# A change to a kernel

A Trainium2 kernel in raw Bass. Each change is traced through the code before it is run; then its result is given, and at the end why.

## The inputs

From the reference program:

~~~python
kernel_name = 'mk_gps_d1_gnn_r8_a14c37'
~~~

The reference program's inputs, by name, type and shape:

~~~text
x: float32 [1250, 768]
src: int32 [40000]
dst: int32 [40000]
L0_gnn_W1: float32 [768, 1024]
L0_gnn_a_src1: float32 [4, 256]
L0_gnn_a_dst1: float32 [4, 256]
L0_gnn_b1: float32 [1024]
L0_gnn_g1: float32 [1024]
L0_gnn_be1: float32 [1024]
L0_gnn_Wr1: float32 [768, 1024]
L0_gnn_br1: float32 [1024]
L0_gnn_W2: float32 [1024, 768]
L0_gnn_a_src2: float32 [1, 768]
L0_gnn_a_dst2: float32 [1, 768]
L0_gnn_b2: float32 [768]
L0_gnn_g2: float32 [768]
L0_gnn_be2: float32 [768]
L0_gnn_Wr2: float32 [1024, 768]
L0_gnn_br2: float32 [768]
L0_mix_W_qkv: float32 [768, 2304]
L0_mix_b_qkv: float32 [2304]
L0_mix_W_out: float32 [768, 768]
L0_mix_b_out: float32 [768]
L0_ffn_gate_w: float32 [768, 4]
L0_ffn_gate_b: float32 [4]
L0_ffn_gate_center: float32 [4]
L0_ffn_w1: float32 [4, 768, 384]
L0_ffn_b1: float32 [4, 384]
L0_ffn_w2: float32 [4, 384, 768]
L0_ffn_b2: float32 [4, 768]
~~~

## The kernel

This version passes the check below. Parts that the changes do not touch are left out, as marked.

~~~python
from contextlib import ExitStack
import concourse.bass as bass
from concourse import mybir
F32 = mybir.dt.float32
BF16 = mybir.dt.bfloat16
U16 = mybir.dt.uint16
I32 = mybir.dt.int32
ALU = mybir.AluOpType
ACT = mybir.ActivationFunctionType
AX_X = mybir.AxisListType.X
NEG = -1.0e30
KB = 256
N, D = 1250, 768
R = 125
T = N // R
KD = D // 128
HEADS, HID = 4, 256
# ... lines 18 to 20 left out
CH = 125
QC = 4
QUADS = EDGES // (CH * QC)
WW = 50
WINDOWS = N // WW
# ... lines 26 to 31 stand in the diff
MIX_EPS = 1e-6
class Shared:
    pass
class Chain:
    def __init__(self, eng, s):
        self.eng, self.sem, self.count = eng, s, 0
    def __call__(self, ins):
        self.count += 1
        ins.then_inc(self.sem, 1)
        self.eng.wait_ge(self.sem, self.count)
def area(m, kb, words, parts=128):
    return m.arena[0:parts, int(kb * KB):int(kb * KB) + words]
def rows_of(v, n=R):
    return v.rearrange("(o n) -> o n", o=1).broadcast_to([n, v.shape[0]])
# ... lines 46 to 49 left out
def moments(dve, link, stats, t, src, mv, done):
# ... lines 51 to 53 left out
    dve.bn_stats(stats[0:R, t % 2, 0:6], src[:, 0:half]).then_inc(link.sem, 1)
# ... lines 55 to 57 left out
def mixer_phase(nc, m, io):
    X = area(m, 0, T * D, R).rearrange("p (t c) -> p t c", t=T)
    QT = area(m, 30, KD * N).rearrange("p (k n) -> p k n", k=KD)
    K = area(m, 60, T * D, R).rearrange("p (t c) -> p t c", t=T)
    V = area(m, 120, T * D, R).rearrange("p (t c) -> p t c", t=T)
    W_SLOT = [area(m, 150 + 9 * i, KD * 384).rearrange("p (k c) -> p k c", k=KD) for i in range(2)]
    XN = [area(m, 168 + 3 * i, D, R) for i in range(2)]
    KVB = area(m, 168, KD * 256).rearrange("p (k a c) -> p k a c", k=KD, a=2)
    BROW = area(m, 174, 2 * D, R)
    BO = area(m, 180, D, R)
    TM = [area(m, 183 + 2 * i, 500) for i in range(2)]
    BD = area(m, 187, 128)
    BQ = area(m, 187.5, KD)
    XNT, ps = m.XNT, m.ps
    x_in, w_in = m.sems("x_in", T), m.sems("w_qkv_in", 2)
    b_in, const_ok = m.sem("b_in"), m.sem("const_ok")
    mv_ok, sd_ok, xn_ok, xt_ok, xnt_ok, xb_ok = (m.sem(s) for s in ("mv_ok", "sd_ok", "xn_ok", "xt_ok", "xnt_ok", "xb_ok"))
    prod_ok, prod_out, min_ok, exp_ok, phi_ok = (m.sem(s) for s in ("prod_ok", "prod_out", "min_ok", "exp_ok", "phi_ok"))
    kv_ok, kvb_ok, y_ok, yt_ok, o_ok, o_out, res_out = (
        m.sem(s) for s in ("kv_ok", "kvb_ok", "y_ok", "yt_ok", "o_ok", "o_out", "res_out"))
    dve_own = m.sem("dve_own1")
    UNITS = ([("q", s, (i, j)) for s in range(2) for i in range(3) for j in range(3)]
# ... lines 80 to 83 left out
    def unit_out(u):
        kind, s, at = UNITS[u]
# ... lines 86 to 89 left out
    with nc.Block() as block:
        @block.sync
        def _(sp):
# ... lines 93 to 96 left out
            sp.dma_start(BROW, rows_of(io.b_qkv[D:3 * D])).then_inc(b_in, 16)
            sp.dma_start(BO, rows_of(io.b_out)).then_inc(b_in, 16)
            with nc.allow_non_contiguous_dma(reason="768 words, once"):
                sp.dma_start(BQ, io.b_qkv[0:D].rearrange("(k p) -> p k", p=128)).then_inc(b_in, 16)
# ... lines 101 to 109 left out
        def _(pool):
            pool.memset(m.ident[:], 0.0).then_inc(const_ok, 1)
            pool.memset(m.ones[:], 1.0).then_inc(const_ok, 1)
# ... lines 113 to 115 left out
            pool.affine_select(out=m.ident[:], in_=m.ident[:], compare_op=ALU.not_equal, fill=1.0, base=0,
                               pattern=[[-1, 128]], channel_multiplier=1).then_inc(const_ok, 1)
# ... lines 118 to 122 left out
            pool.wait_ge(b_in, 48)
            for t in range(T):
                pool.wait_ge(xn_ok, t + 1)
                pool.tensor_tensor(X[:, t, :], X[:, t, :], BO, ALU.add).then_inc(xb_ok, 1)
# ... lines 127 to 134 left out
        def _(act):
            def copy_xt(t):
                for j in range(2):
                    act.wait_ge(xt_ok, 2 * t + j + 1)
# ... lines 139 to 141 left out
            for t in range(T):
                act.wait_ge(mv_ok, t + 1)
                act.activation(m.sd[0:R, t:t + 1], m.mv[0:R, t, 1:2], ACT.Sqrt, bias=m.eps[0:R, :]).then_inc(sd_ok, 1)
# ... lines 145 to 153 left out
        def _(dve):
            link = Chain(dve, dve_own)
            def normalise(t):
                dve.wait_ge(sd_ok, t + 1)
                link(dve.reciprocal(m.rstd[0:R, t:t + 1], m.sd[0:R, t:t + 1]))
                if t >= 2:
                    dve.wait_ge(xt_ok, 2 * (t - 1))
                dve.tensor_scalar(XN[t % 2], X[:, t, :], m.mv[0:R, t, 0:1], m.rstd[0:R, t:t + 1],
                                  ALU.subtract, ALU.mult).then_inc(xn_ok, 1)
# ... lines 163 to 168 left out
            dve.wait_ge(b_in, 48)
            def finish_phi(u):
# ... lines 171 to 173 left out
                dve.scalar_tensor_tensor(out=z, in0=z, scalar=0.0, in1=tm, op0=ALU.max, op1=ALU.add).then_inc(phi_ok, 1)
# ... lines 175 to 198 left out
            for u in range(2 * T):
                s, t = divmod(u, T)
                dve.wait_ge(o_ok, u + 1)
                part = X[:, t, 384 * s:384 * s + 384]
                dve.tensor_tensor(part, ps[0:R, 4 + u % 4, 0:384], part, ALU.add).then_inc(o_out, 1)
        @block.tensor
        def _(pe):
            pe.wait_ge(const_ok, 7)
            for t in range(T):
                pe.wait_ge(xn_ok, t + 1)
                for j in range(2):
                    if t >= 2:
                        pe.wait_ge(xnt_ok, 2 * (t - 2) + j + 1)
                    for k in range(3):
                        tr = pe.transpose(ps[:, 2 * (t % 2) + j, R * k:R * k + R],
# ... lines 214 to 216 left out
            for u, (kind, s, at) in enumerate(UNITS):
# ... lines 218 to 222 left out
                for k in range(KD):
# ... lines 224 to 228 left out
                    mm = pe.matmul(ps[0:p, u % 4, 0:w], a, b, start=k == 0, stop=k == KD - 1)
# ... lines 230 to 232 left out
            for j in range(KD):
# ... lines 234 to 238 left out
                for t in range(T):
                    mm = pe.matmul(ps[:, 4 + j % 2, 128:256], K[:, t, c], m.ones[0:R, :], start=t == 0, stop=t == T - 1)
# ... lines 241 to 249 left out
            for u in range(2 * T):
# ... lines 251 to 254 left out
                for k in range(KD):
                    mm = pe.matmul(ps[0:R, 4 + u % 4, 0:384], QT[:, k, R * t:R * t + R], W_SLOT[s][:, k, :],
                                   start=k == 0, stop=k == KD - 1)
                mm.then_inc(o_ok, 1)
class Graph:
# ... lines 260 to 286 left out
        self.hot_ok, self.hot_free, self.count_ok, self.c_ok, self.cb_ok, self.mask_ps, self.mask_ok = (
            m.sem(s) for s in ("hot_ok", "hot_free", "count_ok", "c_ok", "cb_ok", "gmask_ps", "gmask_ok"))
# ... lines 289 to 301 left out
    def pool_constants(self, pool):
        ok = self.const_ok
        pool.iota(self.WSTART, [[WW, WINDOWS]], base=0, channel_multiplier=0, allow_small_or_imprecise_dtypes=True).then_inc(ok, 1)
        pool.iota(self.QIDX, [[1, 2]], base=0, channel_multiplier=1, allow_small_or_imprecise_dtypes=True).then_inc(ok, 1)
# ... lines 306 to 309 left out
        pool.affine_select(out=self.DIAG, in_=self.DIAG, compare_op=ALU.not_equal, fill=1.0, base=-self.SHIFT,
                           pattern=[[1, self.DIAG.shape[1]]], channel_multiplier=-T).then_inc(ok, 1)
        pool.tensor_copy(self.IDB, self.m.ident[0:R, 0:R]).then_inc(ok, 1)
    def dve_keys(self, dve, link):
        EF, EA, EK, KEYS, LOHI, ps = self.EF, self.EA, self.EK, self.KEYS, self.LOHI, self.m.ps
# ... lines 315 to 342 left out
        link(dve.scalar_tensor_tensor(out=LOHI[:, 1:2], in0=LOHI[:, 0:1], scalar=1.0, in1=LOHI[:, 1:2],
                                      op0=ALU.add, op1=ALU.max))
# ... lines 345 to 358 left out
    def dve_window(self, dve, w):
        first, end = self.bounds_of(dve, w)
        with dve.Fori(first, end) as q:
            dve.reg_add(self.dve_quad, self.dve_quad, 1)
            dve.wait_ge(self.hot_free, self.dve_quad)
            off = dve.snap(self.dve_slot, min_val=0, max_val=512 * (RING - 1))
# ... lines 365 to 370 left out
    def pe_keys(self, pe):
        ps, ident, KEYS = self.m.ps, self.m.ident, self.KEYS
# ... lines 373 to 376 left out
    def pe_edges(self, pe):
        ps, ident = self.m.ps, self.m.ident
        for a in range(2):
            pe.wait_ge(self.ek_ok, a + 1)
            for k in range(QC):
                tr = pe.transpose(ps[0:CH, 2 + a, QUADS * k:QUADS * (k + 1)], self.EK[:, a, CH * k:CH * (k + 1)],
# ... lines 383 to 392 left out
    def pe_window(self, pe, w):
# ... lines 394 to 404 left out
        with pe.Fori(first, end) as q:
            off = pe.snap(self.pe_slot, min_val=0, max_val=512 * (RING - 1))
            for k in range(QC):
                pe.reg_add(self.pe_chunk, self.pe_chunk, 1)
                pe.wait_ge(self.hot_ok, self.pe_chunk)
                mm = pe.matmul(out, self.b_slot(off, k), self.key_slot(off, k), start=False, stop=False)
# ... lines 411 to 414 left out
    def pe_turn(self, pe, pair):
        pe.wait_ge(self.cb_ok, self.PER * (pair + 1))
        for half in range(2):
            for i, (t0, n) in enumerate(self.ROUNDS):
# ... lines 419 to 421 left out
                for t in range(n):
                    mm = pe.matmul(self.m.ps[0:R, 6 + at % 2, R * t:R * t + R],
# ... lines 424 to 441 left out
class Attention:
    def __init__(self, m, name, heads, width, XL, kb):
# ... lines 444 to 451 left out
        sm = area(m, kb + 19.5, 128, R)
# ... lines 453 to 456 left out
        sem = {s: m.sem(f"{name}_{s}") for s in ("score_ok", "dg_ok", "spread_ok", "asb_ok", "max_ok", "lre_ok",
# ... lines 458 to 515 left out
    def act(self, act):
        m = self.m
        def lrelu(g, t):
# ... lines 519 to 522 left out
            act.activation(self.WK[at % 4][:, 0:R * n], m.ps[0:R, 4 + 2 * (g % 2), 0:R * n], ACT.Relu,
                           bias=m.AS8[:, h, t:t + 1], scale=0.8).then_inc(self.lre_ok, 1)
# ... lines 525 to 542 left out
        link(dve.tensor_tensor_reduce(out=self.JUNK, in0=self.ASB, in1=self.m.MT[:, t, :], scale=1.0, scalar=2 * NEG,
                                      op0=ALU.subtract, op1=ALU.max, accum_out=self.MX[:, t:t + 1]))
    def dve_maxima(self, dve, link, h):
        link(dve.tensor_tensor(self.Z, self.MX, self.m.AD[:, h, :], ALU.add))
        link(dve.scalar_tensor_tensor(out=self.M, in0=self.Z, scalar=0.2, in1=self.Z, op0=ALU.mult, op1=ALU.max))
# ... lines 548 to 590 left out
    def pe(self, pe):
# ... lines 592 to 594 left out
        for g in range(self.ngroups):
# ... lines 596 to 599 left out
            for i in range(n):
# ... lines 601 to 603 left out
                for b in range(self.nb):
                    c, w = (0, self.width + 1) if self.nb == 1 else ((0, 384), (384, 385))[b]
                    bank = (tile % 2) * self.nb + b
                    for t in range(T):
                        if i == 0 and b == 0:
                            pe.wait_ge(self.p_ok, T * g + t + 1)
                        mm = pe.matmul(m.ps[0:R, bank, 0:w], self.P[g % 2][:, t, R * i:R * i + R],
# ... lines 611 to 614 left out
def gat1_phase(nc, m, io):
    XL = area(m, 130, HEADS * T * (HID + 1), R).rearrange("p (h t c) -> p h t c", h=HEADS, t=T)
    H = area(m, 90, T * HC, R).rearrange("p (t c) -> p t c", t=T)
    W_SLOT = [area(m, 60 + 6 * i, KD * HID).rearrange("p (k c) -> p k c", k=KD) for i in range(2)]
# ... lines 619 to 621 left out
    XNT, ps = m.XNT, m.ps
# ... lines 623 to 625 left out
    prod_ok, prod_out, r1_out, own = m.sem("prod1_ok"), m.sem("prod1_out"), m.sems("r1_out", 2), m.sem("dve_own3")
    UNITS = [(s, t) for s in range(2 * HEADS) for t in range(T)]
# ... lines 628 to 644 left out
    with nc.Block() as block:
        @block.sync
        def _(sp):
# ... lines 648 to 652 left out
            for i in range(2 * HEADS):
# ... lines 654 to 659 left out
                if i == 0:
                    sp.dma_start(A_ROWS[:, 0:HC], rows_of(io.a_src1.rearrange("h c -> (h c)"))).then_inc(a_in, 16)
                    sp.dma_start(A_ROWS[:, HC:2 * HC], rows_of(io.a_dst1.rearrange("h c -> (h c)"))).then_inc(a_in, 16)
# ... lines 663 to 673 left out
        def _(act):
            def copy_unit(u):
                s, t = UNITS[u]
                act.wait_ge(prod_ok, u + 1)
                if s < HEADS:
                    act.copy(XL[:, s, t, 0:HID], ps[0:R, u % 2, 0:HID]).then_inc(prod_out, 1)
                else:
                    if u >= T * HEADS + 2:
                        act.wait_ge(r1_out[u % 2], 16 * ((u - T * HEADS) // 2))
                    act.copy(ST[u % 2], ps[0:R, u % 2, 0:HID]).then_inc(prod_out, 1)
# ... lines 684 to 695 left out
        def _(dve):
            link = Chain(dve, own)
            def scores(u):
# ... lines 699 to 704 left out
                if t == T - 1:
                    dve.tensor_scalar(m.AS8[:, h, :], m.AS[:, h, :], 0.8, None, ALU.mult)
                    dve.tensor_scalar(m.AS2[:, h, :], m.AS[:, h, :], 0.2, None, ALU.mult).then_inc(att.score_ok, 1)
# ... lines 708 to 719 left out
            dve.wait_ge(graph.mask_ok, 3 * T)
            def finish(tile):
# ... lines 722 to 725 left out
                dve.tensor_scalar(H[:, t, HID * h:HID * (h + 1)], ps[0:R, tile % 2, 0:HID], att.DEN[:, 1:2], None,
                                  ALU.mult).then_inc(att.agg_out, 1)
            att.dve(dve, link, finish)
        @block.tensor
        def _(pe):
            def unit(u):
# ... lines 732 to 735 left out
                for k in range(KD):
                    mm = pe.matmul(ps[0:R, u % 2, 0:HID], XNT[:, k, R * t:R * t + R], W_SLOT[s % 2][:, k, :],
                                   start=k == 0, stop=k == KD - 1)
                mm.then_inc(prod_ok, 1)
            graph.pe_start(pe)
            for kind, i in STEPS:
                if kind == "unit":
                    unit(i)
                elif kind == "keys":
                    graph.pe_keys(pe)
                elif kind == "edges":
                    graph.pe_edges(pe)
                elif kind == "window":
                    graph.pe_window(pe, i)
                elif kind == "turn":
                    graph.pe_turn(pe, i)
                elif kind == "scores":
# ... lines 753 to 757 left out
def gat2_phase(nc, m, io):
    H = area(m, 90, T * HC, R).rearrange("p (t c) -> p t c", t=T)
    H1T = area(m, 130, KH * N).rearrange("p (k n) -> p k n", k=KH)
    ROWS = area(m, 50, 4 * HC, R)
    R1 = [area(m, 66 + 4 * i, HC, R) for i in range(2)]
    WC = 256
    NS = D // WC
    W_SLOT = [area(m, 74 + 8 * i, KH * WC).rearrange("p (k c) -> p k c", k=KH) for i in range(2)]
    ST = [area(m, 201.5 + i, WC, R) for i in range(2)]
    XL = area(m, 171, T * (D + 1), R).rearrange("p (t c) -> p t c", t=T)
# ... lines 768 to 774 stand in the diff
        m.sem(s) for s in ("hb_ok", "rb_ok", "mv1_ok", "sd1_ok", "h1_ok", "ht_ok", "h1t_ok"))
    prod_ok, prod_out, r2_out, own = m.sem("prod2_ok"), m.sem("prod2_out"), m.sems("r2_out", 2), m.sem("dve_own4")
    UNITS = [(s, t) for s in range(2 * NS) for t in range(T)]
    def row(i):
        return ROWS[:, HC * i:HC * (i + 1)]
    with nc.Block() as block:
        @block.sync
        def _(sp):
            for i, v in enumerate((io.b1, io.g1, io.be1, io.br1)):
                sp.dma_start(row(i), rows_of(v)).then_inc(row_in, 16)
            for i in range(2):
                sp.dma_start(W_SLOT[i], slab_of(io.W2, WC * i, WC)).then_inc(w_in[i], 16)
            for t in range(T):
# ... lines 788 to 793 stand in the diff
            def store_r2(i):
                for u in range(T * i, T * (i + 1)):
                    sp.wait_ge(prod_out, T * NS + u + 1)
                    sp.dma_start(m.r2_d[u % T * R:(u % T + 1) * R, WC * i:WC * (i + 1)], ST[u % 2]).then_inc(r2_out[u % 2], 16)
            for i in range(2, 2 * NS):
                if i - 2 >= NS:
                    store_r2(i - 2 - NS)
                sp.wait_ge(prod_ok, T * (i - 1))
                w = io.W2 if i < NS else io.Wr2
# ... lines 803 to 812 stand in the diff
                pool.tensor_tensor(H[:, t, :], H[:, t, :], row(0), ALU.add).then_inc(hb_ok, 1)
                pool.wait_ge(r1_in[t % 2], 16 * (t // 2 + 1))
                pool.tensor_tensor(R1[t % 2], R1[t % 2], row(3), ALU.add).then_inc(rb_ok, 1)
            pool.wait_ge(ht_ok, 2 * T)
            att.pool(pool)
        @block.scalar
        def _(act):
            def copy_h1(t):
                for j in range(2):
                    act.wait_ge(ht_ok, 2 * t + j + 1)
                    act.copy(H1T[:, 4 * j:4 * j + 4, R * t:R * t + R],
                             ps[:, 2 + 2 * (t % 2) + j, 0:4 * R].rearrange("p (k n) -> p k n", k=4)).then_inc(h1t_ok, 1)
            def deviation(t):
                act.wait_ge(mv_ok, t + 1)
                act.activation(m.sd[0:R, t:t + 1], m.mv[0:R, t, 1:2], ACT.Sqrt, bias=m.eps[0:R, :]).then_inc(sd_ok, 1)
            def projections():
                for u, (s, t) in enumerate(UNITS):
# ... lines 830 to 841 left out
                    if s < NS:
                        act.copy(XL[:, t, WC * s:WC * (s + 1)], ps[0:R, u % 2, 0:WC]).then_inc(prod_out, 1)
                    else:
                        if u >= T * NS + 2:
                            act.wait_ge(r2_out[u % 2], 16 * ((u - T * NS) // 2))
                        act.copy(ST[u % 2], ps[0:R, u % 2, 0:WC]).then_inc(prod_out, 1)
# ... lines 848 to 850 left out
        def _(dve):
            link = Chain(dve, own)
            dve.wait_ge(row_in, 64)
            def rest(t):
# ... lines 855 to 861 left out
                dve.scalar_tensor_tensor(out=h, in0=h, scalar=0.0, in1=R1[t % 2], op0=ALU.max, op1=ALU.add).then_inc(h1_ok, 1)
# ... lines 863 to 869 left out
            for t in range(T):
                dve.wait_ge(prod_out, T * (NS - 1) + t + 1)
                for i, col in ((0, m.AS), (1, m.AD)):
                    link(dve.tensor_tensor_reduce(out=TJ, in0=XL[:, t, 0:D], in1=A_ROWS[:, D * i:D * (i + 1)], scale=1.0,
                                                  scalar=0.0, op0=ALU.mult, op1=ALU.add, accum_out=col[:, 0, t:t + 1]))
            dve.tensor_scalar(m.AS8[:, 0, :], m.AS[:, 0, :], 0.8, None, ALU.mult)
            dve.tensor_scalar(m.AS2[:, 0, :], m.AS[:, 0, :], 0.2, None, ALU.mult).then_inc(att.score_ok, 1)
            def finish(t):
                b = 2 * (t % 2)
                dve.wait_ge(att.agg_ok, t + 1)
                link(dve.tensor_scalar(att.DEN[:, 0:1], ps[0:R, b + 1, 384:385], 1e-16, None, ALU.add))
                link(dve.reciprocal(att.DEN[:, 1:2], att.DEN[:, 0:1]))
                dve.tensor_scalar(H2[:, t, :].rearrange("p (j c) -> p j c", j=2), ps[0:R, b:b + 2, 0:384], att.DEN[:, 1:2],
                                  None, ALU.mult).then_inc(att.agg_out, 1)
            att.dve(dve, link, finish)
        @block.tensor
        def _(pe):
            def turn_h1(t):
                pe.wait_ge(h1_ok, t + 1)
                for j in range(2):
                    if t >= 2:
                        pe.wait_ge(h1t_ok, 2 * (t - 2) + j + 1)
                    for k in range(4):
                        tr = pe.transpose(ps[:, 2 + 2 * (t % 2) + j, R * k:R * k + R],
                                          H[:, t, (4 * j + k) * 128:(4 * j + k + 1) * 128], m.ident[0:R, 0:R])
                    tr.then_inc(ht_ok, 1)
            for u, (s, t) in enumerate(UNITS):
# ... lines 897 to 907 left out
                for k in range(KH):
                    mm = pe.matmul(ps[0:R, u % 2, 0:WC], H1T[:, k, R * t:R * t + R], W_SLOT[s % 2][:, k, :],
                                   start=k == 0, stop=k == KH - 1)
                mm.then_inc(prod_ok, 1)
            pe.wait_ge(prod_out, len(UNITS))
            pe.wait_ge(ones_ok, 1)
# ... lines 914 to 947 stand in the diff
        @block.sync
# ... lines 949 to 979 stand in the diff
                pool.tensor_tensor(H2[:, t, :], H2[:, t, :], row(0), ALU.add).then_inc(hb_ok, 1)
                pool.wait_ge(p_in[t % 2], 32 * (t // 2 + 1))
# ... lines 982 to 1018 stand in the diff
                link(dve.reciprocal(m.rstd[0:R, t:t + 1], m.sd[0:R, t:t + 1]))
                link(dve.tensor_scalar(h, h, m.mv[0:R, t, 0:1], m.rstd[0:R, t:t + 1], ALU.subtract, ALU.mult))
                link(dve.tensor_tensor(h, h, row(1), ALU.mult))
                dve.wait_ge(rr_ok, 2 * t + 3)
                dve.tensor_tensor(X1[:, t, :], h, R2[t % 2], ALU.add).then_inc(x1_ok, 1)
                dve.wait_ge(x1_ok, t + 1)
                moments(dve, link, m.wstats, t, X1[:, t, :], m.mw, mw_ok)
# ... lines 1026 to 1034 stand in the diff
                    dve.wait_ge(hb_ok, t + 1)
                    moments(dve, link, m.stats, t, H2[:, t, :], m.mv, mv_ok)
                if 1 <= t <= T:
# ... lines 1038 to 1071 stand in the diff
                    if t >= 2:
# ... lines 1073 to 1119 stand in the diff
        def sem(name):
            return ctx.enter_context(nc.semaphore(name))
        def sb(name, shape):
            return ctx.enter_context(nc.sbuf_tensor(name, shape, F32))
        m = Shared()
        m.nc = nc
        m.sem, m.sems = sem, lambda name, n: [sem(f"{name}{i}") for i in range(n)]
        m.arena = sb("arena", [128, 205 * KB])
        m.ident, m.ones, m.eps = sb("ident", [128, 128]), sb("ones", [128, 128]), sb("eps", [128, 1])
        m.stats, m.wstats = sb("stats", [128, 2, 12]), sb("wstats", [128, 2, 12])
        m.mv, m.sd, m.rstd = sb("mv", [128, T, 2]), sb("sd", [128, T]), sb("rstd", [128, T])
        m.mw, m.sw, m.rw = sb("mw", [128, T, 2]), sb("sw", [128, T]), sb("rw", [128, T])
        m.AS, m.AD, m.AS2, m.AS8 = (sb(s, [R, HEADS, T]) for s in ("scores_src", "scores_dst", "src_02", "src_08"))
        m.ps = ctx.enter_context(nc.psum_tensor("ps", [128, 8, 512], F32))
        m.XNT = area(m, 90, KD * N).rearrange("p (k n) -> p k n", k=KD)
        m.C = area(m, 0, T * N // 2, R).bitcast(U16).rearrange("p (t n) -> p t n", t=T)
# ... lines 1136 to 1141 stand in the diff
        io.W1, io.a_src1, io.a_dst1 = args["L0_gnn_W1"], args["L0_gnn_a_src1"], args["L0_gnn_a_dst1"]
        io.b1, io.g1, io.be1 = args["L0_gnn_b1"], args["L0_gnn_g1"], args["L0_gnn_be1"]
        io.Wr1, io.br1, io.W2 = args["L0_gnn_Wr1"], args["L0_gnn_br1"], args["L0_gnn_W2"]
        io.a_src2, io.a_dst2, io.b2 = args["L0_gnn_a_src2"], args["L0_gnn_a_dst2"], args["L0_gnn_b2"]
        io.g2, io.be2, io.Wr2 = args["L0_gnn_g2"], args["L0_gnn_be2"], args["L0_gnn_Wr2"]
        io.br2, io.W_qkv, io.b_qkv = args["L0_gnn_br2"], args["L0_mix_W_qkv"], args["L0_mix_b_qkv"]
        io.W_out, io.b_out, io.gate_w = args["L0_mix_W_out"], args["L0_mix_b_out"], args["L0_ffn_gate_w"]
        io.gate_b, io.gate_center, io.w1 = args["L0_ffn_gate_b"], args["L0_ffn_gate_center"], args["L0_ffn_w1"]
        io.fb1, io.w2, io.fb2 = args["L0_ffn_b1"], args["L0_ffn_w2"], args["L0_ffn_b2"]
        io.out = out
# ... lines 1152 to 1155 left out
def kernel(**inputs):
# ... lines 1157 to 1162 left out
    for name in inputs:
        a = _np.ascontiguousarray(inputs[name])
        arrays[f"in_{name}_dram"] = a
        args[name] = nc.dram_tensor(f"in_{name}_dram", a.shape, _mybir.dt.from_np(a.dtype), kind="ExternalInput").ap()
    out = nc.dram_tensor("out_0_dram", (N, D), F32, kind="ExternalOutput").ap()
# ... lines 1168 to 1170 left out
~~~

## The check

Each version is built for the chip and then run in the instruction-level simulator with its race detector on. The run must end, and the outputs must be finite and agree with the reference within bounds. A version can fail by a data race, a semaphore race, a deadlock, NaN or inf, wrong values, a read of memory that it has not written, or a refusal by the build. The simulator fills memory that was never written with NaN and refuses most reads of bytes that still belong to an earlier tile. The race detector takes semaphore waits and drains, with what follows from them, as order. Queue order serves between TensorE's matmuls and transposes, except in the row-tile case below; on another engine it does not order a compute instruction's write after an earlier compute instruction's read, whatever the distance. It also counts as data races, when nothing orders them, two engines on one PSUM bank and 32-partition quadrant, reads included; two matmuls from different row tiles of one tiling mode into one bank and quadrant; and two Pool instructions in which different Q7 cores both read or both write the same 16 partitions, the cores being counted from each operand's start partition. A wait on an engine's compute instruction covers its earlier compute instructions. Most reads of SBUF or PSUM bytes last written under another tensor's name are refused, padding included.

## Change 1, to the kernel above

~~~diff
--- before.py
+++ after.py
@@ -26,6 +26,7 @@
 RING = 4
 E_FFN, H_FFN = 4, 384
 KF = H_FFN // 128
+SLOTS = (N + E_FFN * 127) // 128
 SPANS = [(0, 500), (500, 500), (1000, 250)]
 GROUPS = [(0, 4), (4, 3), (7, 3)]
 LN_EPS = 1e-5
@@ -768,7 +769,9 @@
     A_ROWS = area(m, 114, 2 * D, R)
     TJ = area(m, 120, D, R)
     H2 = area(m, 127, T * D, R).rearrange("p (t c) -> p t c", t=T)
+    ZERO = area(m, 203.5, 384)
     ps = m.ps
+    zero_ok, zero_out = m.sem("zero_ok"), m.sem("zero_out")
     att = Attention(m, "gat2", 1, D, lambda h, t: XL[:, t, :], 90)
     row_in, r1_in, w_in, a_in, ones_ok = m.sem("row1_in"), m.sems("r1_in", 2), m.sems("w2_in", 2), m.sem("a2_in"), m.sem("xl2_ones")
     hb_ok, rb_ok, mv_ok, sd_ok, h1_ok, ht_ok, h1t_ok = (
@@ -788,6 +791,9 @@
                 if t >= 2:
                     sp.wait_ge(h1_ok, t - 1)
                 sp.dma_start(R1[t % 2], tile_rows(m.r1_d, t)).then_inc(r1_in[t % 2], 16)
+            sp.wait_ge(zero_ok, 1)
+            sp.dma_start(m.xg_d.rearrange("(p a) (b c) -> p (a b) c", p=128, b=2),
+                         ZERO.unsqueeze(1).broadcast_to([128, 2 * SLOTS, 384])).then_inc(zero_out, 16)
             sp.wait_ge(ht_ok, 2 * T)
             for i, v in enumerate((io.a_src2, io.a_dst2)):
                 sp.dma_start(A_ROWS[:, D * i:D * (i + 1)], rows_of(v.rearrange("h c -> (h c)"))).then_inc(a_in, 16)
@@ -803,10 +809,12 @@
                 sp.dma_start(W_SLOT[i % 2], slab_of(w, WC * (i % NS), WC)).then_inc(w_in[i % 2], 16)
             for i in range(NS - 2, NS):
                 store_r2(i)
+            sp.wait_ge(zero_out, 16)
             for i in range(2):
                 sp.wait_ge(r2_out[i], 16 * T * NS // 2)
         @block.gpsimd
         def _(pool):
+            pool.memset(ZERO, 0.0).then_inc(zero_ok, 1)
             pool.memset(XL[:, :, D:D + 1], 1.0).then_inc(ones_ok, 1)
             pool.wait_ge(row_in, 64)
             for t in range(T):
@@ -914,34 +922,49 @@
             att.pe(pe)
 def ffn_phase(nc, m, io):
     X1 = area(m, 0, T * D, R).rearrange("p (t c) -> p t c", t=T)
-    X2T = area(m, 30, KD * N).rearrange("p (k n) -> p k n", k=KD)
-    W1S = [area(m, 60 + 9 * i, KD * H_FFN).rearrange("p (k c) -> p k c", k=KD) for i in range(2)]
-    XN = [area(m, 78 + 3 * i, D, R) for i in range(2)]
-    MASK = area(m, 78, E_FFN * N).rearrange("p (e n) -> p e n", e=E_FFN)
+    XN = area(m, 30, T * D, R).rearrange("p (t c) -> p t c", t=T)
+    YG = XN
+    W1F = area(m, 60, E_FFN * KD * H_FFN)
+    W2F = area(m, 157, E_FFN * KF * D)
     ROWS = area(m, 98, 4 * D, R)
     R2 = [area(m, 110 + 3 * i, D, R) for i in range(2)]
     RES = [area(m, 116 + 3 * i, D, R) for i in range(2)]
     H2 = area(m, 127, T * D, R).rearrange("p (t c) -> p t c", t=T)
-    HT = area(m, 98, E_FFN * KF * N).rearrange("p (g n) -> p g n", g=E_FFN * KF)
-    W2F = area(m, 157, E_FFN * KF * D).rearrange("p (g c) -> p g c", g=E_FFN * KF)
-    B1C = area(m, 193, E_FFN * KF)
-    GW = area(m, 193.25, KD * E_FFN).rearrange("p (k e) -> p k e", k=KD)
-    GB = area(m, 193.5, 2 * E_FFN, R)
-    SC = area(m, 193.75, T * E_FFN, R).rearrange("p (t e) -> p t e", t=T)
-    OH = area(m, 194, T * E_FFN, R).rearrange("p (t e) -> p t e", t=T)
-    MXS = area(m, 194.25, 2 * T, R)
-    SEL = area(m, 194.5, E_FFN * 128, E_FFN).rearrange("p (e c) -> p e c", e=E_FFN)
-    B2F = area(m, 196.5, D, E_FFN)
-    OHT = area(m, 199.5, N, E_FFN)
+    XG = [area(m, 98 + 3 * i, D) for i in range(2)]
+    XGT = [area(m, 104 + 3 * i, D).rearrange("p (k n) -> p k n", k=KD) for i in range(2)]
+    HS = [area(m, 110 + 1.5 * i, H_FFN) for i in range(2)]
+    HST = [area(m, 113 + 1.5 * i, H_FFN).rearrange("p (k n) -> p k n", k=KF) for i in range(2)]
+    YS = [area(m, 116 + 3 * i, D) for i in range(2)]
+    sm = [area(m, 193 + i / 4, 64) for i in range(16)]
+    SC, OH, CNT, RUN, POS = (x[0:R, 0:T * E_FFN].rearrange("p (t e) -> p t e", t=T) for x in sm[0:5])
+    TOTAL, TILES, START = sm[5][0:R, 0:4], sm[5][0:R, 4:8], sm[5][0:R, 8:12]
+    BEST, TAKEN = sm[6][0:R, 0:T], sm[6][0:R, T:2 * T]
+    STEP = sm[7][0:R, 0:SLOTS]
+    FULL = sm[8][0:R, 0:T * E_FFN].rearrange("p (e k) -> p e k", e=E_FFN)
+    EXP = sm[9][0:R, 0:SLOTS]
+    EOFF = sm[10][0:1, 0:SLOTS].bitcast(I32)
+    POSI = sm[11][0:R, 0:T].bitcast(I32)
+    PIDX = sm[12][0:R, 0:2]
+    GB = sm[13][0:R, 0:2 * E_FFN]
+    SHARE = sm[15][0:E_FFN, 0:SLOTS]
+    TMP = sm[14][0:R, 0:2 * SLOTS].rearrange("p (a j) -> p a j", a=2)
+    TRI = area(m, 197, R, R)
+    GW = area(m, 197.75, KD * E_FFN).rearrange("p (k e) -> p k e", k=KD)
+    SEL = area(m, 122, SLOTS * 128, E_FFN).rearrange("p (j c) -> p j c", j=SLOTS)
+    B1F = area(m, 129, H_FFN, E_FFN)
+    B2F = area(m, 131, D, E_FFN)
+    XT = [area(m, 199 + 3 * i, KD * R).rearrange("p (k n) -> p k n", k=KD) for i in range(2)]
+    WE = KD * H_FFN
     ps = m.ps
-    row_in, p_in, w1_in, w2_in, out_d = m.sem("row2_in"), m.sems("part_in", 2), m.sems("wf1_in", 2), m.sem("wf2_in"), m.sem("out_stored")
+    row_in, p_in, w1_in, w2_in, b_in, out_d = (
+        m.sem("row2_in"), m.sems("part_in", 2), m.sem("wf1_in"), m.sem("wf2_in"), m.sem("bf_in"), m.sem("out_stored"))
     rr_ok, hb_ok, mv_ok, sd_ok, x1_ok, mw_ok, sw_ok, xn_ok, xt_ok, x2_ok = (
         m.sem(s) for s in ("rr_ok", "hb2_ok", "mv2_ok", "sd2_ok", "x1_ok", "mw_ok", "sw_ok", "xn2_ok", "xt2_ok", "x2_ok"))
-    gate_ok, oh_ok, oht_ps, oht_ok, sel_ok, mask_ps, mask_ok = (
-        m.sem(s) for s in ("gate_ok", "oh_ok", "oht_ps", "oht_ok", "sel_ok", "mask_ps", "mask_ok"))
-    up_ok, gelu_ok, ht_ok, down_ok, out_ok, own = (m.sem(s) for s in ("up_ok", "gelu_ok", "hm_ok", "down_ok", "out_ok", "dve_own5"))
-    G = E_FFN * KF
-    UP = [(g, j) for g in range(G) for j in range(3)]
+    const, gate_one, gate_ok, oh_ok, rank_ok, pos_ok, off_ok, sel_ok = (
+        m.sem(s) for s in ("route_const", "gate_one", "gate_ok", "oh_ok", "rank_ok", "pos_ok", "off_ok", "sel_ok"))
+    sent, xg_in, y_out, yg_in = m.sem("xg_sent"), m.sems("xg_in", 2), m.sems("y_out", 2), m.sem("yg_in")
+    gt_ps, gt_ok, up_ok, gelu_ok, hst_ps, hst_ok, down_ok, ys_ok, out_ok, own = (
+        m.sem(s) for s in ("gt_ps", "gt_ok", "up_ok", "gelu_ok", "hst_ps", "hst_ok", "down_ok", "ys_ok", "out_ok", "dve_own5"))
     def row(i):
         return ROWS[:, D * i:D * (i + 1)]
     with nc.Block() as block:
@@ -949,31 +972,41 @@
         def _(sp):
             for i, v in enumerate((io.b2, io.g2, io.be2, io.br2)):
                 sp.dma_start(row(i), rows_of(v)).then_inc(row_in, 16)
-            sp.dma_start(GW, io.gate_w.rearrange("(k p) e -> p k e", p=128)).then_inc(row_in, 16)
-            sp.dma_start(GB[:, 0:E_FFN], rows_of(io.gate_b)).then_inc(row_in, 16)
-            sp.dma_start(GB[:, E_FFN:2 * E_FFN], rows_of(io.gate_center)).then_inc(row_in, 16)
-            sp.dma_start(B2F, io.fb2).then_inc(row_in, 16)
-            with nc.allow_non_contiguous_dma(reason="1536 words, once"):
-                sp.dma_start(B1C, io.fb1.rearrange("e (k p) -> p (e k)", p=128)).then_inc(row_in, 16)
-            for e in range(2):
-                sp.dma_start(W1S[e], io.w1[e].rearrange("(k p) c -> p k c", p=128)).then_inc(w1_in[e], 16)
             for t in range(T):
                 if t >= 2:
                     sp.wait_ge(x1_ok, t - 1)
                 sp.dma_start(R2[t % 2], tile_rows(m.r2_d, t)).then_inc(p_in[t % 2], 16)
                 sp.dma_start(RES[t % 2], tile_rows(m.res_d, t)).then_inc(p_in[t % 2], 16)
-            for e in range(E_FFN):
-                sp.dma_start(W2F[:, KF * e:KF * (e + 1), :], io.w2[e].rearrange("(k p) c -> p k c", p=128)).then_inc(w2_in, 16)
-            for e in range(2, E_FFN):
-                sp.wait_ge(up_ok, 3 * KF * (e - 1))
-                sp.dma_start(W1S[e % 2], io.w1[e].rearrange("(k p) c -> p k c", p=128)).then_inc(w1_in[e % 2], 16)
-            for t in range(T):
-                sp.wait_ge(out_ok, T + t + 1)
+                if t == 1:
+                    sp.dma_start(GW, io.gate_w.rearrange("(k p) e -> p k e", p=128)).then_inc(row_in, 16)
+                    sp.dma_start(GB[:, 0:E_FFN], rows_of(io.gate_b)).then_inc(row_in, 16)
+                    sp.dma_start(GB[:, E_FFN:2 * E_FFN], rows_of(io.gate_center)).then_inc(row_in, 16)
+            sp.wait_ge(x1_ok, T)
+            sp.dma_start(B1F, io.fb1).then_inc(b_in, 16)
+            sp.dma_start(B2F, io.fb2).then_inc(b_in, 16)
+            sp.wait_ge(sent, 16 * T)
+            for j in range(SLOTS + 1):
+                if j < SLOTS:
+                    if j >= 2:
+                        sp.wait_ge(gt_ps, 2 * (j - 1))
+                    sp.dma_start(XG[j % 2], m.xg_d[128 * j:128 * (j + 1), :]).then_inc(xg_in[j % 2], 16)
+                if j >= 1:
+                    i = j - 1
+                    sp.wait_ge(ys_ok, 2 * (i + 1))
+                    sp.dma_start(m.y_d[128 * i:128 * (i + 1), :], YS[i % 2]).then_inc(y_out[i % 2], 16)
+            for i in range(2):
+                sp.wait_ge(y_out[i], 16 * ((SLOTS + 1 - i) // 2))
+            for t in range(T):
+                sp.wait_ge(out_ok, t + 1)
                 sp.dma_start(tile_rows(io.out, t), X1[:, t, :]).then_inc(out_d, 16)
             sp.wait_ge(out_d, 16 * T)
         @block.gpsimd
         def _(pool):
-            pool.wait_ge(row_in, 16 * 9)
+            pool.iota(STEP, [[1, SLOTS]], base=0, channel_multiplier=0, allow_small_or_imprecise_dtypes=True).then_inc(const, 1)
+            pool.iota(PIDX, [[1, 2]], base=0, channel_multiplier=1, allow_small_or_imprecise_dtypes=True).then_inc(const, 1)
+            pool.affine_select(out=TRI, in_=m.ones[0:R, 0:R], compare_op=ALU.is_gt, fill=0.0, base=0,
+                               pattern=[[1, R]], channel_multiplier=-1).then_inc(const, 1)
+            pool.wait_ge(row_in, 16 * 4)
             pool.tensor_tensor(row(3), row(3), row(2), ALU.add).then_inc(rr_ok, 1)
             pool.wait_ge(rr_ok, 1)
             for t in range(T):
@@ -982,37 +1015,51 @@
                 pool.tensor_tensor(R2[t % 2], R2[t % 2], RES[t % 2], ALU.add).then_inc(rr_ok, 1)
                 pool.wait_ge(rr_ok, 2 * t + 2)
                 pool.tensor_tensor(R2[t % 2], R2[t % 2], row(3), ALU.add).then_inc(rr_ok, 1)
+            pool.wait_ge(pos_ok, 1)
+            for t in range(T):
+                pool.indirect_dma_start(m.xg_d, bass.IndirectOffsetOnAxis(ap=POSI[:, t:t + 1], axis=0), XN[:, t, :], None)\
+                    .then_inc(sent, 16)
+            for i in range(2):
+                pool.wait_ge(y_out[i], 16 * ((SLOTS + 1 - i) // 2))
+            for t in range(T):
+                pool.indirect_dma_start(YG[:, t, :], None, m.y_d, bass.IndirectOffsetOnAxis(ap=POSI[:, t:t + 1], axis=0))\
+                    .then_inc(yg_in, 16)
         @block.scalar
         def _(act):
             def copy_x2(t):
                 for j in range(2):
                     act.wait_ge(xt_ok, 2 * t + j + 1)
-                    act.copy(X2T[:, 3 * j:3 * j + 3, R * t:R * t + R],
+                    act.copy(XT[t % 2][:, 3 * j:3 * j + 3, :],
                              ps[:, 2 * (t % 2) + j, 0:3 * R].rearrange("p (k n) -> p k n", k=3)).then_inc(x2_ok, 1)
             for t in range(T + 1):
                 if t < T:
                     act.wait_ge(mv_ok, t + 1)
                     act.activation(m.sd[0:R, t:t + 1], m.mv[0:R, t, 1:2], ACT.Sqrt, bias=m.eps[0:R, :]).then_inc(sd_ok, 1)
+                if t < E_FFN:
+                    act.dma_start(W1F[:, WE * t:WE * (t + 1)].rearrange("p (k c) -> p k c", k=KD),
+                                  io.w1[t].rearrange("(k p) c -> p k c", p=128)).then_inc(w1_in, 16)
+                elif t < 2 * E_FFN:
+                    act.dma_start(W2F[:, WE * (t - E_FFN):WE * (t - E_FFN + 1)].rearrange("p (k c) -> p k c", k=KF),
+                                  io.w2[t - E_FFN].rearrange("(k p) c -> p k c", p=128)).then_inc(w2_in, 16)
                 if t >= 1:
                     act.wait_ge(mw_ok, t)
                     act.activation(m.sw[0:R, t - 1:t], m.mw[0:R, t - 1, 1:2], ACT.Sqrt, bias=m.eps[0:R, :]).then_inc(sw_ok, 1)
                 if t >= 2:
                     copy_x2(t - 2)
             copy_x2(T - 1)
-            for i in range(3 * E_FFN):
-                e, (c, w) = i // 3, SPANS[i % 3]
-                act.wait_ge(mask_ps, i + 1)
-                act.copy(MASK[:, e, c:c + w], ps[:, i % 2, 0:w]).then_inc(mask_ok, 1)
-            for u, (g, j) in enumerate(UP):
-                c, w = SPANS[j]
-                act.wait_ge(up_ok, u + 1)
-                act.activation(HT[:, g, c:c + w], ps[:, 2 + u % 2, 0:w], ACT.Gelu, bias=B1C[:, g:g + 1]).then_inc(gelu_ok, 1)
+            for j in range(SLOTS):
+                for i in range(2):
+                    act.wait_ge(gt_ps, 2 * j + i + 1)
+                    act.copy(XGT[j % 2][:, 3 * i:3 * i + 3, :],
+                             ps[:, i, 0:384].rearrange("p (k n) -> p k n", k=3)).then_inc(gt_ok, 1)
+                act.wait_ge(up_ok, j + 1)
+                if j >= 2:
+                    act.wait_ge(hst_ps, j - 1)
+                act.activation(HS[j % 2], ps[:, 3, 0:H_FFN], ACT.Gelu).then_inc(gelu_ok, 1)
         @block.vector
         def _(dve):
             link = Chain(dve, own)
-            dve.wait_ge(row_in, 16 * 9)
-            for e in range(E_FFN):
-                dve.tensor_scalar(SEL[:, e, :], m.ones[0:E_FFN, :], m.ident[0:E_FFN, e:e + 1], None, ALU.mult).then_inc(sel_ok, 1)
+            dve.wait_ge(row_in, 16 * 4)
             def x1_tile(t):
                 h = H2[:, t, :]
                 dve.wait_ge(sd_ok, t + 1)
@@ -1026,9 +1073,7 @@
             def xn_tile(t):
                 dve.wait_ge(sw_ok, t + 1)
                 link(dve.reciprocal(m.rw[0:R, t:t + 1], m.sw[0:R, t:t + 1]))
-                if t >= 2:
-                    dve.wait_ge(xt_ok, 2 * (t - 1))
-                dve.tensor_scalar(XN[t % 2], X1[:, t, :], m.mw[0:R, t, 0:1], m.rw[0:R, t:t + 1], ALU.subtract,
+                dve.tensor_scalar(XN[:, t, :], X1[:, t, :], m.mw[0:R, t, 0:1], m.rw[0:R, t:t + 1], ALU.subtract,
                                   ALU.mult).then_inc(xn_ok, 1)
             for t in range(T + 2):
                 if t < T:
@@ -1038,34 +1083,66 @@
                     x1_tile(t - 1)
                 if t >= 2:
                     xn_tile(t - 2)
+            dve.wait_ge(row_in, 16 * 7)
             link(dve.tensor_tensor(GB[:, 0:E_FFN], GB[:, 0:E_FFN], GB[:, E_FFN:2 * E_FFN], ALU.subtract))
             dve.wait_ge(gate_ok, 1)
             link(dve.tensor_tensor(SC, ps[0:R, 4, 0:T * E_FFN].rearrange("p (t e) -> p t e", t=T),
                                    GB[:, 0:E_FFN].unsqueeze(1).broadcast_to([R, T, E_FFN]), ALU.add))
-            best, taken = MXS[:, 0:T], MXS[:, T:2 * T]
-            link(dve.tensor_reduce(best, SC, AX_X, ALU.max))
-            link(dve.tensor_tensor(SC, SC, best.unsqueeze(2).broadcast_to([R, T, E_FFN]), ALU.is_equal))
-            link(dve.tensor_copy(taken, SC[:, :, 0]))
+            link(dve.tensor_reduce(BEST, SC, AX_X, ALU.max))
+            link(dve.tensor_tensor(SC, SC, BEST.unsqueeze(2).broadcast_to([R, T, E_FFN]), ALU.is_equal))
+            link(dve.tensor_copy(TAKEN, SC[:, :, 0]))
             link(dve.tensor_copy(OH[:, :, 0], SC[:, :, 0]))
             for e in range(1, E_FFN):
-                link(dve.tensor_tensor(OH[:, :, e], taken, SC[:, :, e], ALU.is_lt))
-                link(dve.tensor_tensor(taken, taken, SC[:, :, e], ALU.max))
+                link(dve.tensor_tensor(OH[:, :, e], TAKEN, SC[:, :, e], ALU.is_lt))
+                link(dve.tensor_tensor(TAKEN, TAKEN, SC[:, :, e], ALU.max))
             dve.engine_nop().then_inc(oh_ok, 1)
-            for j, (c, w) in enumerate(SPANS):
-                dve.wait_ge(oht_ps, j + 1)
-                dve.tensor_copy(OHT[:, c:c + w], ps[0:E_FFN, 5 + j, 0:w]).then_inc(oht_ok, 1)
-            dve.wait_ge(mask_ok, 3 * E_FFN)
-            for u, (g, j) in enumerate(UP):
-                c, w = SPANS[j]
-                dve.wait_ge(gelu_ok, u + 1)
-                dve.tensor_tensor(HT[:, g, c:c + w], HT[:, g, c:c + w], MASK[:, g // KF, c:c + w], ALU.mult).then_inc(ht_ok, 1)
-            for u in range(2 * T):
-                s, t = divmod(u, T)
-                part = X1[:, t, 384 * s:384 * s + 384]
-                dve.wait_ge(down_ok, u + 1)
-                dve.tensor_tensor(part, ps[0:R, 4 + u % 4, 0:384], part, ALU.add).then_inc(out_ok, 1)
+            dve.wait_ge(rank_ok, 1)
+            link(dve.tensor_copy(CNT, ps[0:R, 5, 64:64 + T * E_FFN].rearrange("p (t e) -> p t e", t=T)))
+            link(dve.tensor_scalar(RUN[:, 0, :], CNT[:, 0, :], 0.0, None, ALU.mult))
+            for t in range(1, T):
+                link(dve.tensor_tensor(RUN[:, t, :], RUN[:, t - 1, :], CNT[:, t - 1, :], ALU.add))
+            link(dve.tensor_tensor(TOTAL, RUN[:, T - 1, :], CNT[:, T - 1, :], ALU.add))
+            dve.wait_ge(const, 3)
+            link(dve.tensor_scalar(BEST, STEP[:, 0:T], 128.0, None, ALU.mult))
+            link(dve.tensor_tensor(FULL, TOTAL.unsqueeze(2).broadcast_to([R, E_FFN, T]),
+                                   BEST.unsqueeze(1).broadcast_to([R, E_FFN, T]), ALU.is_gt))
+            link(dve.tensor_reduce(TILES, FULL, AX_X, ALU.add))
+            link(dve.tensor_scalar(START[:, 0:1], TILES[:, 0:1], 0.0, None, ALU.mult))
+            for e in range(1, E_FFN):
+                link(dve.tensor_tensor(START[:, e:e + 1], START[:, e - 1:e], TILES[:, e - 1:e], ALU.add))
+            link(dve.tensor_scalar(TAKEN[:, 0:E_FFN], START, 128.0, None, ALU.mult))
+            link(dve.tensor_tensor(RUN, RUN, TAKEN[:, 0:E_FFN].unsqueeze(1).broadcast_to([R, T, E_FFN]), ALU.add))
+            link(dve.tensor_tensor(POS, RUN, ps[0:R, 5, 0:T * E_FFN].rearrange("p (t e) -> p t e", t=T), ALU.add))
+            link(dve.tensor_tensor(POS, POS, OH, ALU.mult))
+            link(dve.tensor_reduce(BEST, POS, AX_X, ALU.add))
+            dve.tensor_copy(POSI, BEST).then_inc(pos_ok, 1)
+            link(dve.tensor_scalar(EXP, STEP, START[:, 1:2], None, ALU.is_ge))
+            for e in range(2, E_FFN):
+                link(dve.tensor_scalar(TMP[:, 0, :], STEP, START[:, e:e + 1], None, ALU.is_ge))
+                link(dve.tensor_tensor(EXP, EXP, TMP[:, 0, :], ALU.add))
+            dve.tensor_scalar(EOFF, EXP[0:1, :], float(WE), None, ALU.mult).then_inc(off_ok, 1)
+            link(dve.tensor_scalar(SHARE, EXP[0:E_FFN, :], PIDX[0:E_FFN, 0:1], None, ALU.is_equal))
+            dve.wait_ge(x1_ok, T)
+            dve.tensor_copy(SEL, SHARE.unsqueeze(2).broadcast_to([E_FFN, SLOTS, 128])).then_inc(sel_ok, 1)
+            for j in range(SLOTS):
+                dve.wait_ge(hst_ps, j + 1)
+                dve.tensor_copy(HST[j % 2], ps[:, 2, 0:H_FFN].rearrange("p (k n) -> p k n", k=KF)).then_inc(hst_ok, 1)
+                for i in range(2):
+                    dve.wait_ge(down_ok, 2 * j + i + 1)
+                    if j >= 2:
+                        dve.wait_ge(y_out[j % 2], 16 * (j // 2))
+                    dve.tensor_copy(YS[j % 2][:, 384 * i:384 * i + 384], ps[:, 4 + 2 * (j % 2) + i, 0:384]).then_inc(ys_ok, 1)
+            for t in range(T):
+                dve.wait_ge(yg_in, 16 * (t + 1))
+                dve.tensor_tensor(X1[:, t, :], X1[:, t, :], YG[:, t, :], ALU.add).then_inc(out_ok, 1)
         @block.tensor
         def _(pe):
+            def gate(t):
+                pe.wait_ge(x2_ok, 2 * t + 2)
+                for k in range(KD):
+                    mm = pe.matmul(ps[0:R, 4, E_FFN * t:E_FFN * (t + 1)], XT[t % 2][:, k, :], GW[:, k, :],
+                                   start=k == 0, stop=k == KD - 1)
+                return mm
             for t in range(T):
                 pe.wait_ge(xn_ok, t + 1)
                 for j in range(2):
@@ -1073,47 +1150,62 @@
                         pe.wait_ge(x2_ok, 2 * (t - 2) + j + 1)
                     for k in range(3):
                         tr = pe.transpose(ps[:, 2 * (t % 2) + j, R * k:R * k + R],
-                                          XN[t % 2][:, (3 * j + k) * 128:(3 * j + k + 1) * 128], m.ident[0:R, 0:R])
+                                          XN[:, t, (3 * j + k) * 128:(3 * j + k + 1) * 128], m.ident[0:R, 0:R])
                     tr.then_inc(xt_ok, 1)
-            pe.wait_ge(row_in, 16 * 9)
-            for t in range(T):
-                pe.wait_ge(x2_ok, 2 * t + 2)
-                for k in range(KD):
-                    mm = pe.matmul(ps[0:R, 4, E_FFN * t:E_FFN * (t + 1)], X2T[:, k, R * t:R * t + R], GW[:, k, :],
-                                   start=k == 0, stop=k == KD - 1)
-            mm.then_inc(gate_ok, 1)
+                if t == 0:
+                    pe.wait_ge(row_in, 16 * 7)
+                else:
+                    gate(t - 1).then_inc(gate_one, 1)
+            gate(T - 1).then_inc(gate_ok, 1)
             pe.wait_ge(oh_ok, 1)
-            for j, (c, w) in enumerate(SPANS):
-                for i in range(w // R):
-                    tr = pe.transpose(ps[0:E_FFN, 5 + j, R * i:R * i + R], OH[:, c // R + i, :], m.ident[0:R, 0:R])
-                tr.then_inc(oht_ps, 1)
-            pe.wait_ge(oht_ok, 3)
-            pe.wait_ge(sel_ok, E_FFN)
-            for i in range(3 * E_FFN):
-                e, (c, w) = i // 3, SPANS[i % 3]
-                if i >= 2:
-                    pe.wait_ge(mask_ok, i - 1)
-                pe.matmul(ps[:, i % 2, 0:w], SEL[:, e, :], OHT[:, c:c + w], start=True, stop=True).then_inc(mask_ps, 1)
-            for u, (g, j) in enumerate(UP):
-                e, f, (c, w) = g // KF, g % KF, SPANS[j]
-                pe.wait_ge(w1_in[e % 2], 16 * (e // 2 + 1))
-                if u >= 2:
-                    pe.wait_ge(gelu_ok, u - 1)
-                for k in range(KD):
-                    mm = pe.matmul(ps[:, 2 + u % 2, 0:w], W1S[e % 2][:, k, 128 * f:128 * f + 128], X2T[:, k, c:c + w],
-                                   start=k == 0, stop=k == KD - 1)
-                mm.then_inc(up_ok, 1)
-            pe.wait_ge(ht_ok, len(UP))
+            pe.wait_ge(const, 3)
+            pe.matmul(ps[0:R, 5, 0:T * E_FFN], TRI, OH.rearrange("p t e -> p (t e)"), start=True, stop=True)
+            pe.matmul(ps[0:R, 5, 64:64 + T * E_FFN], m.ones[0:R, 0:R], OH.rearrange("p t e -> p (t e)"), start=True, stop=True)\
+              .then_inc(rank_ok, 1)
+            pe.wait_ge(off_ok, 1)
+            pe.wait_ge(sel_ok, 1)
+            pe.wait_ge(b_in, 32)
+            pe.wait_ge(w1_in, 16 * E_FFN)
             pe.wait_ge(w2_in, 16 * E_FFN)
-            for u in range(2 * T):
-                s, t = divmod(u, T)
-                if u >= 4:
-                    pe.wait_ge(out_ok, u - 3)
-                for g in range(G):
-                    pe.matmul(ps[0:R, 4 + u % 4, 0:384], HT[:, g, R * t:R * t + R], W2F[:, g, 384 * s:384 * s + 384],
-                              start=g == 0, stop=False)
-                pe.matmul(ps[0:R, 4 + u % 4, 0:384], OHT[:, R * t:R * t + R], B2F[:, 384 * s:384 * s + 384],
-                          start=False, stop=True).then_inc(down_ok, 1)
+            off = None
+            for j in range(SLOTS + 1):
+                before = off
+                if j < SLOTS:
+                    off = pe.value_load(EOFF[0:1, j:j + 1], min_val=0, max_val=(E_FFN - 1) * WE)
+                    pe.wait_ge(xg_in[j % 2], 16 * (j // 2 + 1))
+                    for i in range(2):
+                        if j >= 1:
+                            pe.wait_ge(gt_ok, 2 * (j - 1) + i + 1)
+                        for k in range(3):
+                            tr = pe.transpose(ps[:, i, 128 * k:128 * (k + 1)], XG[j % 2][:, (3 * i + k) * 128:(3 * i + k + 1) * 128],
+                                              m.ident[:])
+                        tr.then_inc(gt_ps, 1)
+                if j >= 1:
+                    i = j - 1
+                    pe.wait_ge(gelu_ok, i + 1)
+                    if i >= 1:
+                        pe.wait_ge(hst_ok, i)
+                    for k in range(KF):
+                        tr = pe.transpose(ps[:, 2, 128 * k:128 * (k + 1)], HS[i % 2][:, 128 * k:128 * (k + 1)], m.ident[:])
+                    tr.then_inc(hst_ps, 1)
+                if j < SLOTS:
+                    pe.wait_ge(gt_ok, 2 * (j + 1))
+                    for k in range(KD):
+                        pe.matmul(ps[:, 3, 0:H_FFN], XGT[j % 2][:, k, :], W1F[:, H_FFN * k:H_FFN * (k + 1) + (E_FFN - 1) * WE][:, bass.ds(off, H_FFN)],
+                                  start=k == 0, stop=False)
+                    pe.matmul(ps[:, 3, 0:H_FFN], SEL[:, j, :], B1F, start=False, stop=True).then_inc(up_ok, 1)
+                if j >= 1:
+                    i = j - 1
+                    pe.wait_ge(hst_ok, i + 1)
+                    for h in range(2):
+                        out = ps[:, 4 + 2 * (i % 2) + h, 0:384]
+                        if i >= 2:
+                            pe.wait_ge(ys_ok, 2 * (i - 2) + h + 1)
+                        for k in range(KF):
+                            c = D * k + 384 * h
+                            pe.matmul(out, HST[i % 2][:, k, :], W2F[:, c:c + 384 + (E_FFN - 1) * WE][:, bass.ds(before, 384)],
+                                      start=k == 0, stop=False)
+                        pe.matmul(out, SEL[:, i, :], B2F[:, 384 * h:384 * h + 384], start=False, stop=True).then_inc(down_ok, 1)
 def gps_block(nc, args, out):
     ctx = ExitStack()
     with ctx:
@@ -1136,6 +1228,8 @@
         m.MT = area(m, 24.5, T * N // 2, R).bitcast(BF16).rearrange("p (t n) -> p t n", t=T)
         m.res_d = nc.dram_tensor("res_scratch", (N, D), F32, kind="Internal").ap()
         m.r1_d = nc.dram_tensor("r1_scratch", (N, HC), F32, kind="Internal").ap()
+        m.xg_d = nc.dram_tensor("xg_scratch", (128 * SLOTS, D), F32, kind="Internal").ap()
+        m.y_d = nc.dram_tensor("y_scratch", (128 * SLOTS, D), F32, kind="Internal").ap()
         m.r2_d = nc.dram_tensor("r2_scratch", (N, D), F32, kind="Internal").ap()
         io = Shared()
         io.x, io.src, io.dst = args["x"], args["src"], args["dst"]
~~~

### Trace

1. Hunks in order.
- Constants: `SLOTS = (1250 + 508) // 128 = 13`.
- gat2: `ZERO` at 203.5, `zero_ok`, `zero_out`, a Pool memset, and an SP DMA that zero-fills `m.xg_d`.
- ffn layout: `XN` becomes 10 tiles; `W2F` loses its rearrange, `SEL` and `B2F` move; new `XG`, `XGT`, `HS`, `HST`, `YS`, `W1F`, `sm`, `TRI`, `B1F`, `XT`; new semaphores.
- SP: `GW` and both `GB` loads move behind `t == 1` and still raise `row_in`; slot loop over `XG` and `y_d`.
- Pool: iotas, `TRI`, `row_in` wait lowered to 64, ten scatters, ten gathers.
- Act: weight DMAs, `XT` copies, slot loop. DVE: routing sums, slot loop, final add. PE: interleaved gate, rank matmuls, slot loop with register offsets.
- Scratch tensors `xg_d` and `y_d`, each [1664, 768].

2. Space. `W1F` holds 4·6·384 = 9216 words, 36 KiB, so 60–96. `W2F` is 36 KiB, 157–193, starting where `H2` (127–157) ends. `sm` runs 193–197, `TRI` 125 words to 197.49, `GW` 24 words from 197.75. `XT[1]` starts at 202 and takes 750 words, ending at 204.93 of 205. `ZERO` takes 384 words, 203.5–205, and gat2's `ST[1]` ends at 203.5. `SEL` takes 1664 words, 122–128.5, over `H2` tile 0; DVE writes it after `dve.wait_ge(x1_ok, T)`. `B1F` and `B2F` also land in `H2`, behind SP's `x1_ok` wait. Everything fits.

3. Zero fill. `xg_d` viewed with p = 128 gives a = 13, b = 2, c = 384; destination [128, 26, 384] matches the broadcast source. SP waits `zero_ok` 1, after the memset, and later `zero_out` 16 before the block ends. So padding rows of `xg_d` are zeros before the ffn block scatters. `y_d` gets all 13 tiles written from 128-partition `YS`. Unwritten scratch is ruled out.

4. Is 13 slots enough? Four counts summing to 1250 need at most floor((1250 + 4·127)/128) = 13 tiles. `EXP` for unused tail slots stays at most 3, so the offset is at most 3·2304 = 6912. With k = 5, the `W1F` slice ends at 2304 + 6912 = 9216; for `W2F`, c = 1920 ends at 1920 + 384 + 6912 = 9216. Both stay in bounds.

5. Is `XT[t % 2]` overwritten before its gate matmul reads it? Act's copy for t = 2 waits `xt_ok` 5, raised by PE's transposes of t = 2. `gate(0)` is issued in PE's trip t = 1, before them, and a wait on an engine's compute instruction covers its earlier compute instructions. For t = 9 the same holds with `gate(7)` in trip 8. PE at trip t = 0 waits `row_in` 112, and SP issues those loads at its own t = 1, before any `x1_ok` wait, so no cycle forms.

6. Does `pool.wait_ge(row_in, 16 * 4)` still mean the four rows? SP issues four `row(i)` loads (+16 each), then `R2`/`RES` for t = 0 and for t = 1, each on `p_in`. At `t == 1` it issues `GW`, `GB[:, 0:4]` and `GB[:, 4:8]`, again with `.then_inc(row_in, 16)`. The only wait in this loop is under `if t >= 2`. Thus all seven loads may be in flight with no wait between them.

7. The total of `row_in` is 112. A value of 64 can be three rows (48) plus `GW` (16), or a mixture of partial engine counts. The Trainium skill page "DMA: Bandwidth & Descriptors" says completion is not FIFO per issuing engine, and that two DMAs in flight sharing one semaphore can satisfy a wait for the first from the second's early increments. HWDGE also writes 16 − k at once when a transfer uses k engines: `GB` and the rows use 125 partitions in the destination, so k is below 16 and some increments arrive without data. SP's issue order therefore does not close this.

8. Do the consumers depend on the exact meaning? Pool goes on with `pool.tensor_tensor(row(3), row(3), row(2), ALU.add)`. DVE has `dve.wait_ge(row_in, 16 * 4)` and later reads `row(1)`. The old code waited for 16·9, the full total, so any arrival order served. Now two waits on 64 can be met by different increments, with 112 in flight. Later waits on 112 are sound; the two early ones are not.

9. Is the same shape present elsewhere? Pool issues ten gathers on `yg_in` with no wait between them, and DVE uses `dve.wait_ge(yg_in, 16 * (t + 1))` per tile. At t = 0, the value 16 may be built from several gathers' engine increments, while `YG[:, 0, :]` is incomplete. At t = 9 the wait is for 160, the full total, and is sound; trips 0 to 8 are not. This is a second instance of the fault.

10. `y_out` compared: DVE for j = 2 waits `y_out[0]` 16 before writing `YS[0]`, and the store of tile 2 is issued after `ys_ok` 6, hence after that wait. Only one store per parity is outstanding, so it closes. `p_in` is likewise paced by `x1_ok`; `sent`, `w1_in`, `w2_in` and `b_in` are waited at their totals.

11. Slot loop banks. Bank 3: the up matmul of j follows PE's wait `gelu_ok` j. Banks 0 and 1: `gt_ok` of j − 1. Bank 2: `hst_ok`. Banks 4–7: `ys_ok` of i − 2. `XG[j % 2]` reload at j = 2 waits `gt_ps` 2, slot 0's transposes. `HS[j % 2]` at j = 2 waits `hst_ps` 1. `HST` at j = 2 waits `hst_ps` 3, issued after `down` of slot 0. No gap or cycle here. For the new `value_load` and indirect forms, nothing printed indicates a refusal; the Trainium skill does not say.

12. Ranking. The early `row_in` wait is met first, at the start of the ffn block; it exists on every schedule, because issue is unordered with the wait. The `yg_in` waits repeat it at the end. A data race on `row(2)`/`row(3)` is the consequence of the same ambiguity, but the wait itself is the direct report. The forecast is a semaphore race on `row_in`.

Verdict before the run: it fails with a semaphore race (chance of passing: 6 in 100).

### Result

The version failed with a semaphore race.

~~~text
SemaphoreRace: DVE (I-13293) waits for semaphore $205 row2_in >= 64, which can be met by SP (I-12878) (incremented it to 16), SP (I-12879) (incremented it to 32), SP (I-12880) (incremented it to 48), SP (I-12881) (incremented it to 64) and also by SP (I-12881) (incremented it to 64), SP (I-12886) (incremented it to 80), SP (I-12887) (incremented it to 96), SP (I-12888) (incremented it to 112): on hardware the wait may pass after either.
~~~

## Trying a fix

Steps 6 to 8 found it: SP's I-12878 to I-12881 are the four rows, and I-12886 to I-12888, `GW` and the `GB` halves, also feed DVE's `row2_in >= 64`. SP must order them after 64; step 9's `yg_in` waits need the full total.

~~~diff
--- before.py
+++ after.py
@@ -979,4 +979,5 @@
                 sp.dma_start(RES[t % 2], tile_rows(m.res_d, t)).then_inc(p_in[t % 2], 16)
                 if t == 1:
+                    sp.wait_ge(row_in, 16 * 4)
                     sp.dma_start(GW, io.gate_w.rearrange("(k p) e -> p k e", p=128)).then_inc(row_in, 16)
                     sp.dma_start(GB[:, 0:E_FFN], rows_of(io.gate_b)).then_inc(row_in, 16)
@@ -1133,6 +1134,6 @@
                         dve.wait_ge(y_out[j % 2], 16 * (j // 2))
                     dve.tensor_copy(YS[j % 2][:, 384 * i:384 * i + 384], ps[:, 4 + 2 * (j % 2) + i, 0:384]).then_inc(ys_ok, 1)
-            for t in range(T):
-                dve.wait_ge(yg_in, 16 * (t + 1))
+            dve.wait_ge(yg_in, 16 * T)
+            for t in range(T):
                 dve.tensor_tensor(X1[:, t, :], X1[:, t, :], YG[:, t, :], ALU.add).then_inc(out_ok, 1)
         @block.tensor
~~~

The three later loads are issued only after all four rows have landed, so their increments follow everything that the waits for 64 count. SP's new wait depends only on its own issued loads, so no cycle forms. DVE's wait for 160 is the full gather total. No space or semaphore is added. What remains is a second fault hidden until now, most likely in the indirect transfers over `xg_d` and `y_d` or in the register offsets. Chance of passing: 77 in 100.

The patched version passed the check.

The run confirms that the patched version passes the simulator's check; it was not run on a chip. SP's wait for 64 cures the race on `row_in` and keeps the gate loads inside the tile loop, though SP's later loads also stay behind the four rows. The wait `16 * T` on `yg_in` gives up the overlap of the final additions and stores with later gathers. No run tested that hunk alone. The forecast's second, hidden fault did not show.

## Why change 1 failed

The rule that decides the case is that a wait for a count is safe when every increment it did not count is ordered after the wait, or after the increments that it counted. Before the change, the full total of nine loads, 16·9, protected these lines in every arrival order. The Trainium skill's page "DMA: Bandwidth & Descriptors" gives the chip's side: a chip could read rows not yet landed (not run).

The trace in hindsight. Steps 6 to 8 decided it and hold: three more loads on `row_in` with no wait between, and two waits on 64 where the earlier code waited for 144. The message names DVE's wait; step 8 listed Pool's too.

Step 9 finds the same shape in ten gathers on one `yg_in`. The message stops at the first race, so no run shows that fault; the patched version waits there for the full total. Its pass clears, for the build and the simulator, step 11's doubt about a refusal of `value_load` and the indirect forms.

To carry over. When a change lowers a wait below its semaphore's total, or puts further increments on a semaphore that a wait uses at a smaller count, check that something orders the increments that the wait does not count after that wait or after the increments that it counts; otherwise the full total is a safe value.
